# A change to a kernel

A Trainium2 kernel in raw Bass. Each change is traced through the code before it is run; then its result is given, and at the end why.

## The inputs

The reference program's inputs, by name, type and shape:

~~~text
x: float32 [6250, 128]
src: int32 [100000]
dst: int32 [100000]
edge_attr_128: float32 [100000, 128]
edge_attr_64: float32 [100000, 64]
L0_gnn_W: float32 [128, 128]
L0_gnn_att_src: float32 [128]
L0_gnn_att_dst: float32 [128]
L0_gnn_bias: float32 [128]
L0_gnn_We: float32 [64, 128]
L0_gnn_be: float32 [128]
L1_gnn_Wn: float32 [128, 128]
L1_gnn_We1: float32 [128, 128]
L1_gnn_be1: float32 [128]
L1_gnn_We2: float32 [128, 128]
L1_gnn_be2: float32 [128]
L1_gnn_W2: float32 [128, 128]
L1_gnn_b2: float32 [128]
L1_gnn_W3: float32 [128, 128]
L1_gnn_b3: float32 [128]
L2_gnn_W: float32 [128, 128]
L2_gnn_b: float32 [128]
L3_gnn_W1: float32 [128, 128]
L3_gnn_b1: float32 [128]
L3_gnn_W2: float32 [128, 128]
L3_gnn_b2: float32 [128]
~~~

## The kernel

This version passes the check below. Parts that the changes do not touch are left out, as marked.

~~~python
from contextlib import ExitStack
import concourse.bass as bass
from concourse import mybir
F32, BF16, I32, U32 = mybir.dt.float32, mybir.dt.bfloat16, mybir.dt.int32, mybir.dt.uint32
ALU = mybir.AluOpType
ACT = mybir.ActivationFunctionType
AX = mybir.AxisListType
P = 128
N, E, D = 6250, 100000, 128
NB = -(-N // P)
LAST = N - (NB - 1) * P
GRP = 4
STEPS = -(-(E // P + 1 + NB - 1) // GRP) * GRP
TICKS = STEPS // GRP
SG = -(-STEPS // P)
SW = SG * P
EP, EJ = 125, E // 125
LOGN = 17
PLACES = 1 << LOGN
SF = PLACES // P
LOGF = SF.bit_length() - 1
LP = -(-E // SF)
LREST = E - (LP - 1) * SF
NO_NODE = 7000
SRC_BITS, EID_BITS = 13, 17
KEY_BASE = 0x40000000
KEY_MASK = KEY_BASE - 1
PAD_KEY = 0x7F000000
SIGN = 0x80000000
BIG = float(2 ** 100)
LOG2 = 0.6931471824645996
SLOPE = 0.2
EPS = 1e-5
RING = 40
ER = RING // 2
ARENA_WORDS = 29900
COPY_J = 10
class Line:
    def __init__(self, ctx, nc, name):
        self.ctx, self.nc, self.name, self.items, self.phase = ctx, nc, name, [], 0
        self.new_phase()
    def new_phase(self):
        self.sem = self.ctx.enter_context(self.nc.semaphore(f"{self.name}_{self.phase}"))
        self.count, self.phase = 0, self.phase + 1
    def do(self, fn, *after, quiet=False):
        self.items.append((after, fn, None if quiet else (self.sem, 1)))
        if quiet:
            return None
        self.count += 1
        return (self.sem, self.count)
    def dma(self, fn, mark, *after):
        self.items.append((after, fn, (mark[0], 16)))
        return mark
    def play(self, eng):
        self.emit(eng, self.items, {})
    def emit(self, eng, items, seen):
        for after, fn, inc in items:
# ... lines 58 to 73 left out
    def __init__(self, flag, items):
        self.flag, self.items = flag, items
def branch(lines, flag, ready, body):
    kept = []
    for l in lines:
        kept.append((l.items, l.sem, l.count))
        l.items = []
        l.new_phase()
    body()
    for l, (items, sem, count) in zip(lines, kept):
        items.append(((ready,), Branch(flag, l.items), None))
        l.items, l.sem, l.count = items, sem, count
def build_program(nc, A, out):
    with ExitStack() as ctx:
        def sb(name, shape, dt=F32):
            return ctx.enter_context(nc.sbuf_tensor(name, shape, dt))
# ... lines 90 to 103 left out
        def dram(name, shape, dt=F32):
            return nc.dram_tensor(name, shape, dt, kind="Internal").ap()
        def sem(name):
            return ctx.enter_context(nc.semaphore(name))
        bank = [ctx.enter_context(nc.psum_tensor(f"bank{i}", [P, 512], F32)) for i in range(8)]
        V, S, T, G, Y = (Line(ctx, nc, n) for n in ("vector", "scalar", "tensor", "gpsimd", "sync"))
        def barrier(*marks):
            ends = [(l.sem, l.count) for l in (V, S, T, G) if l.count] + list(marks)
            for l in (V, S, T, G, Y):
                l.items.append((tuple(ends), None, None))
            for l in (V, S, T, G):
                l.new_phase()
# ... lines 116 to 127 left out
        ones = sb("ones", [P, P])
        const_done = []
        def c(line, fn, *after):
            t = line.do(fn, *after)
            const_done.append(t)
            return t
        c_iota = c(G, lambda e: e.iota(iota_free[:, :], [[1, P]], base=0, channel_multiplier=0,
# ... lines 135 to 188 left out
        def copy_edge_tile(n):
            i, turn, j = n % 2, n // 2, n * COPY_J
            tile = copy_tile[i]
            free = [(copy_out[i], 16 * turn)] if turn else []
            got = Y.dma(lambda e: e.dma_start(tile[:, :, 0:D], edges[:, j:j + COPY_J, :]),
                        (copy_in[i], 16 * (turn + 1)), *free)
            put = G.do(lambda e: e.tensor_copy(tile[:, :, D].bitcast(U32), copy_dst[:, j:j + COPY_J]),
                       m_index, *free)
            return got, put
        def store_edge_tile(n, got, put):
            i, turn, j = n % 2, n // 2, n * COPY_J
            return Y.dma(lambda e: e.dma_start(edges_dst[:, j:j + COPY_J, :], copy_tile[i][:, :, :]),
                         (copy_out[i], 16 * (turn + 1)), got, put)
        def copy_edges():
            loads = [copy_edge_tile(0)]
            for n in range(n_copy):
                if n + 1 < n_copy:
                    loads.append(copy_edge_tile(n + 1))
                copied.append(store_edge_tile(n, *loads[n]))
                yield
        copied = []
        gat_w = sb_ring("gat_w", [P, D + 2])
# ... lines 211 to 215 left out
        def build_gat_table():
            w0 = S.do(lambda e: e.copy(gat_w[:, 0:D], mats["L0_gnn_W"][:, :]), m_w)
            t = V.do(lambda e: e.tensor_tensor_reduce(out=att_prod[:, :], in0=mats["L0_gnn_W"][:, :],
                                                      in1=rows["L0_gnn_att_src"][:, :], scale=1.0, scalar=0.0,
                                                      op0=ALU.mult, op1=ALU.add, accum_out=gat_w[:, D:D + 1]), m_w)
            t = V.do(lambda e: e.tensor_tensor_reduce(out=att_prod[:, :], in0=mats["L0_gnn_W"][:, :],
                                                      in1=rows["L0_gnn_att_dst"][:, :], scale=1.0, scalar=0.0,
                                                      op0=ALU.mult, op1=ALU.add, accum_out=gat_w[:, D + 1:D + 2]), t)
            z = V.do(lambda e: e.memset(acc[:, NB, :], 0.0))
            z = V.do(lambda e: e.memset(acc[:, 0:NB, D:D + 1], 1.0), z)
            z = V.do(lambda e: e.memset(dst_part[:, NB:NB + 1], 0.0), z)
            sets = [list(range(b, min(b + 3, NB))) for b in range(0, NB, 3)]
            turned_x, evac, prod, kept = {}, {}, {}, {}
            for n in range(len(sets) + 1):
                if n < len(sets):
                    bs = sets[n]
                    for k, b in enumerate(bs):
                        turned_x[n] = T.do(lambda e, b=b, k=k: e.transpose(bank[5][:, k * P:(k + 1) * P], x_sb[:, b, :],
                                                                           ident[:, :]),
                                           m_x, c_ident, *([evac[n - 1]] if n else []), quiet=(k < len(bs) - 1))
                    wid = len(bs) * P
                    evac[n] = S.do(lambda e, n=n, wid=wid: e.copy(xt[n % 2][:, 0:wid], bank[5][:, 0:wid]),
                                   turned_x[n], *([prod[n - 2]] if n > 1 else []))
                if n:
                    n1 = n - 1
                    bs = sets[n1]
                    bk = bank[6 + n1 % 2]
                    for k, b in enumerate(bs):
                        prod[n1] = T.do(lambda e, k=k, n1=n1, bk=bk: e.matmul(
                            bk[:, k * (D + 2):(k + 1) * (D + 2)], xt[n1 % 2][:, k * P:(k + 1) * P], gat_w[:, :],
                            start=True, stop=True), evac[n1], w0, t, *([kept[n1 - 2]] if n1 > 1 else []),
                            quiet=(k < len(bs) - 1))
                    v = bk[:, 0:len(bs) * (D + 2)].rearrange("p (b d) -> p b d", d=D + 2)
                    b0, b1 = bs[0], bs[-1] + 1
                    S.do(lambda e, v=v, b0=b0, b1=b1: e.copy(acc[:, b0:b1, 0:D], v[:, :, 0:D]), prod[n1], z, quiet=True)
                    S.do(lambda e, v=v, b0=b0, b1=b1: e.copy(acc[:, b0:b1, D + 1], v[:, :, D]), quiet=True)
                    kept[n1] = S.do(lambda e, v=v, b0=b0, b1=b1: e.copy(dst_part[:, b0:b1], v[:, :, D + 1]))
            S.dma(lambda e: e.dma_start(gat_table.rearrange("(b p) d -> p b d", p=P), acc[:, 0:NB, :]),
                  m_gat_table, kept[len(sets) - 1], z)
            node_rows_done.append(kept[len(sets) - 1])
            node_rows_done.append(z)
# ... lines 257 to 263 left out
        flip = sb_ring("flip", [P, SF], U32)
        def make_keys(hi, lo, lo_bits, after):
            t = V.do(lambda e: e.memset(keys[0][:, :].bitcast(I32), PAD_KEY), *after)
            k0 = keys[0][0:LP, :]
            t = V.do(lambda e: e.tensor_scalar(k0, hi[:, :], lo_bits, KEY_BASE, ALU.logical_shift_left, ALU.bitwise_or),
                     t, m_list_index)
            return V.do(lambda e: e.tensor_tensor(k0, k0, lo, ALU.bitwise_or), t, c_place)
        def turn_over(src, dst, after):
            v = after
            for h in range(2):
                for q in range(4 * h, 4 * h + 4):
                    t = T.do(lambda e, q=q: e.transpose(bank[3][:, (q % 4) * P:(q % 4 + 1) * P],
                                                        src[:, q * P:(q + 1) * P].bitcast(F32), ident[:, :]),
                             v, c_ident, quiet=(q % 4 != 3))
                v = S.do(lambda e, h=h: e.copy(dst[:, 512 * h:512 * h + 512].bitcast(F32), bank[3][:, :]), t)
            return v
        def sort_keys(t):
            cur = 0
            for k in range(1, LOGN + 1):
                base = place if k == 1 else place_x
                f = V.do(lambda e, k=k, base=base: e.tensor_scalar(
                    flip[:, :], base[:, :], 31 - k, SIGN, ALU.logical_shift_left, ALU.bitwise_and), t, c_px)
                yield
                t = V.do(lambda e, cur=cur: e.tensor_tensor(keys[1 - cur][:, :], keys[cur][:, :], flip[:, :],
                                                            ALU.bitwise_xor), f)
                cur = 1 - cur
                yield
                distances = [1 << j for j in reversed(range(min(k, LOGF)))]
                if k > LOGF:
                    distances = [-(1 << j) for j in reversed(range(k - LOGF))] + distances
                over = False
                for d in distances:
                    if (d < 0) != over:
                        t = turn_over(keys[cur], keys[1 - cur], t)
                        cur, over = 1 - cur, d < 0
                        yield
                    a = keys[cur][:, :].bitcast(F32).rearrange("p (n two m) -> p n two m", two=2, m=abs(d))
                    b = keys[1 - cur][:, :].bitcast(F32).rearrange("p (n two m) -> p n two m", two=2, m=abs(d))
                    V.do(lambda e, a=a, b=b: e.tensor_tensor(b[:, :, 0, :], a[:, :, 0, :], a[:, :, 1, :], ALU.min),
                         t, quiet=True)
                    t = V.do(lambda e, a=a, b=b: e.tensor_tensor(b[:, :, 1, :], a[:, :, 0, :], a[:, :, 1, :], ALU.max), t)
                    cur = 1 - cur
                    yield
            assert cur == 0
            sorted_at.append(t)
        sorted_at = []
        off_bias = sb_ring("off_bias", [P, NB + 1])
        c_ob = c(G, lambda e: e.iota(off_bias[:, :], [[-P, NB + 1]], base=0, channel_multiplier=0,
                                     allow_small_or_imprecise_dtypes=True))
        c_ob = V.do(lambda e: e.tensor_scalar(off_bias[:, :], off_bias[:, :], 0.5, None, ALU.add), c_ob)
        step_no = sb_ring("step_no", [P, SG])
        c_sn = c(G, lambda e: e.iota(step_no[:, :], [[P, SG]], base=0, channel_multiplier=1,
                                     allow_small_or_imprecise_dtypes=True))
        sign_junk = sb_ring("sign_junk", [LP, SF], BF16)
        below = [sb_ring(f"below{k}", [LP, NB + 1]) for k in range(2)]
        offset = sb_ring("offset", [P, NB + 1])
        count = sb_ring("count", [P, NB])
        chunks_i = sb_ring("chunks_i", [P, NB], I32)
        chunks = sb_ring("chunks", [P, NB])
        zeros = sb("zeros", [P, NB + 1])
        c_z = c(V, lambda e: e.memset(zeros[:, :], 0.0))
        chunk_end = sb_ring("chunk_end", [P, NB])
        slack = sb_ring("slack", [P, NB])
        passed = sb_ring("passed", [P, SG, NB])
        passed_w = sb_ring("passed_w", [P, SG, NB])
        blk_col = [sb(f"blk_col{k}", [P, SG]) for k in range(2)]
        start_f = sb_ring("start_f", [P, SG])
        start_u = sb_ring("start_u", [P, SG], U32)
        window = sb_ring("window", [P, SW], U32)
        win_part = flip[:, 0:SW]
        win_f = sb_ring("win_f", [P, SW])
        blk_row = [sb_ring(f"blk_row{k}", [P, SW]) for k in range(2)]
        blk_ints = sb("blk_ints", [33, SW], I32)
        blk_int = [blk_ints[32 * k:32 * k + 1, :] for k in range(2)]
        local = [sb(f"local{k}", [P, SW]) for k in range(2)]
        pick = [sb(f"pick{k}", [P, SW], I32) for k in range(2)]
        def count_below(i, index):
            a = V.do(lambda e: e.memset(below[i][:, 0:1], float(SF)))
            for b in range(1, NB + 1):
                a = S.do(lambda e, b=b: e.activation(sign_junk[:, :], index[:, :], ACT.Sign,
                                                     bias=off_bias[0:LP, b:b + 1], accum_out=below[i][:, b:b + 1]),
                         c_ob, a, m_list_index)
                yield
            counted.append(a)
        counted = []
        def step_table(i, lo_bits, rows_of_table, list_ready, Q):
            blk = blk_col[i]
            mm = T.do(lambda e: e.matmul(bank[3][:, 0:NB + 1], ones[0:LP, :], below[i][:, :], start=True, stop=True),
                      counted[i], *const_done)
            yield
            t = V.do(lambda e: e.tensor_scalar(offset[:, :], bank[3][:, 0:NB + 1], -0.5, float(LP * SF) / 2,
                                               ALU.mult, ALU.add), mm, *table_used)
            t = V.do(lambda e: e.tensor_tensor(count[:, :], offset[:, 1:NB + 1], offset[:, 0:NB], ALU.subtract), t)
            u = V.do(lambda e: e.tensor_scalar(chunks_i[:, :], count[:, :], float(P - 1), None, ALU.add), t)
            u = V.do(lambda e: e.tensor_scalar(chunks_i[:, :], chunks_i[:, :], 7, None, ALU.logical_shift_right), u)
            u = V.do(lambda e: e.tensor_copy(chunks[:, :], chunks_i[:, :]), u)
            w = V.do(lambda e: e.scalar_tensor_tensor(slack[:, :], chunks[:, :], -float(P), count[:, :],
                                                      ALU.mult, ALU.add), u)
            w = V.do(lambda e: e.tensor_tensor_scan(chunk_end[:, :], chunks[:, :], zeros[:, 0:NB], 0.0,
                                                    ALU.add, ALU.add), u, c_z)
            w = V.do(lambda e: e.tensor_tensor(passed[:, :, :], chunk_end[:, :].unsqueeze(1).to_broadcast([P, SG, NB]),
                                               step_no[:, :].unsqueeze(2).to_broadcast([P, SG, NB]), ALU.is_le),
                     w, c_sn)
            r = V.do(lambda e: e.tensor_reduce(blk[:, :], passed[:, :, :], AX.X, ALU.add), w)
            w = V.do(lambda e: e.tensor_tensor(passed_w[:, :, :], passed[:, :, :],
                                               slack[:, :].unsqueeze(1).to_broadcast([P, SG, NB]), ALU.mult), w)
            w = V.do(lambda e: e.tensor_reduce(start_f[:, :], passed_w[:, :, :], AX.X, ALU.add), w)
            w = V.do(lambda e: e.scalar_tensor_tensor(start_u[:, :], step_no[:, :], float(P), start_f[:, :],
                                                      ALU.mult, ALU.add), w)
            m1 = Q.dma(lambda e: e.dma_start(step_block[i].rearrange("(g p) -> p g", p=P), blk[:, :],
                                             allow_slow_non_contiguous=True), (sem(f"blk_out{i}"), 16), r)
            m2 = Q.dma(lambda e: e.dma_start(blk_row[i][:, :], step_block[i].rearrange("(o s) -> o s", o=1)
                                             .to_broadcast([P, SW])), (sem(f"blk_in{i}"), 16), m1)
            m3 = (sem(f"windows{i}"), 16 * SG)
            for g in range(SG):
                G.dma(lambda e, g=g: e.indirect_dma_start(
                    out=window[:, g * P:(g + 1) * P], out_offset=None,
                    in_=sorted_keys[i].rearrange("(n o) -> n o", o=1),
                    in_offset=bass.IndirectOffsetOnAxis(ap=start_u[:, g:g + 1], axis=0)), m3, w, list_ready,
                    *table_used)
            yield
            bi = V.do(lambda e: e.tensor_copy(blk_int[i], blk_row[i][32 * i:32 * i + 1, :]), m2)
            last, got = list(table_used), []
            for part in range(2):
                if part == 0:
                    q = V.do(lambda e: e.tensor_scalar(win_part[:, :], window[:, :], KEY_MASK, lo_bits,
                                                       ALU.bitwise_and, ALU.logical_shift_right), m3, *last)
                else:
                    q = V.do(lambda e: e.tensor_scalar(win_part[:, :], window[:, :], (1 << lo_bits) - 1, None,
                                                       ALU.bitwise_and), m3, *last)
                yield
                q = V.do(lambda e: e.tensor_copy(win_f[:, :], win_part[:, :]), q, *last)
                yield
                for h in range(2):
                    lo, hi = h * 512, min((h + 1) * 512, SW)
                    for g in range(lo // P, hi // P):
                        q2 = T.do(lambda e, g=g: e.transpose(bank[3][:, (g % 4) * P:(g % 4 + 1) * P],
                                                             win_f[:, g * P:(g + 1) * P], ident[:, :]), q)
                    if part == 0:
                        q = V.do(lambda e, lo=lo, hi=hi: e.scalar_tensor_tensor(
                            local[i][:, lo:hi], blk_row[i][:, lo:hi], -float(P), bank[3][:, 0:hi - lo],
                            ALU.mult, ALU.add), q2, m2)
                    else:
                        q = V.do(lambda e, lo=lo, hi=hi: e.tensor_scalar(
                            pick[i][:, lo:hi], bank[3][:, 0:hi - lo], float(rows_of_table - 1), None, ALU.min), q2)
                    got.append(q)
                    yield
                last = [q]
            table_used[:] = last + [bi]
        table_used = []
        def run(generator):
            for _ in generator:
                pass
        ahead = keys[1][0:LP, :]
        z = V.do(lambda e: e.memset(ahead.bitcast(I32), NO_NODE))
        m_ahead = (sem("ahead_loaded"), 32)
        Y.dma(lambda e: e.dma_start(ahead[0:LP - 1, :].bitcast(I32),
                                    A["dst"][1:(LP - 1) * SF + 1].rearrange("(p f) -> p f", f=SF)), m_ahead, z)
        Y.dma(lambda e: e.dma_start(ahead[LP - 1:LP, 0:LREST - 1].bitcast(I32),
                                    A["dst"][(LP - 1) * SF + 1:E].rearrange("(p f) -> p f", p=1)), m_ahead, z)
        descents = sb("descents", [LP, 1])
        unsorted = sb("unsorted", [1, 1], I32)
        q = V.do(lambda e: e.tensor_tensor(flip[0:LP, :].bitcast(F32), list_index["dst"][:, :], ahead, ALU.is_gt),
                 m_ahead, m_list_index)
        q = V.do(lambda e: e.tensor_reduce(descents[:, :], flip[0:LP, :].bitcast(F32), AX.X, ALU.add), q)
        u = T.do(lambda e: e.matmul(bank[3][0:1, 0:1], descents[:, :], ones[0:LP, 0:1], start=True, stop=True),
                 q, *const_done)
        v_flag = V.do(lambda e: e.tensor_scalar(unsorted[:, :], bank[3][0:1, 0:1], FLAG_OFFSET, None, ALU.add), u)
        v_keys = make_keys(list_index["dst"], list_index["src"][:, :], SRC_BITS, [v_flag])
        run(count_below(0, list_index["dst"]))
        branch((V, T, S), unsorted[:, :], v_keys, lambda: run(sort_keys(v_keys)))
        v_list = V.do(lambda e: e.tensor_copy(descents[:, :], descents[:, :]), v_keys)
        l1 = S.dma(lambda e: e.dma_start(sorted_keys[0].rearrange("(p f) -> p f", p=P), keys[0][:, :]),
                   (sem("list0"), 16), v_list)
        run(step_table(0, SRC_BITS, NB * P, l1, S))
        build_gat_table()
        barrier(m_list_index)
        layer0_at = taken[0]
        slot_sem = [sem(f"slot{k}") for k in range(RING)]
        slot_uses = [0] * RING
        gathered = sb_ring("gathered", [P, RING, D + 2])
        hot = [sb_ring(f"hot{k}", [P, GRP, P]) for k in range(2)]
        idle_regs = {}
        def gather(slot, dst, table, index, *after):
            slot_uses[slot] += 1
            return G.dma(lambda e: e.indirect_dma_start(
                out=dst, out_offset=None, in_=table, in_offset=bass.IndirectOffsetOnAxis(ap=index, axis=0)),
                (slot_sem[slot], 16 * slot_uses[slot]), *after)
        def block_registers(which, tick):
            if tick % 4:
                return
            def load(e):
                if "regs" not in idle_regs:
                    idle_regs["regs"] = [e.register(f"block_reg{k}") for k in range(16)]
                    idle_regs["regs"] = [r.__enter__() if hasattr(r, "__enter__") else r for r in idle_regs["regs"]]
                i = tick * GRP
                return e.load(idle_regs["regs"], blk_int[which][:, i:i + 16])
            V.do(load, quiet=True)
        def block_sum(e, i, width):
            b = e.snap(idle_regs["regs"][i % 16], min_val=0, max_val=NB)
            return acc[:, bass.ds(b, 1), 0:width].rearrange("p o d -> p (o d)")
        def pipeline(n, stages, background=()):
            background = list(background)
            stages = sorted(stages, key=lambda s: -s[0])
            for t in range(n + stages[0][0]):
                live = [fn(t - lag) for lag, fn, woven in stages if woven and 0 <= t - lag < n]
                left = [turns for _, turns in background]
                turn = 0
                while live or any(left):
                    live = [g for g in live if next(g, "end") != "end"]
                    turn += 1
                    for k, (gen, _) in enumerate(background):
                        if left[k] and (turn % 3 == 1 or not live):
                            left[k] -= 1
                            next(gen, None)
                for lag, fn, woven in stages:
                    if not woven and 0 <= t - lag < n:
                        fn(t - lag)
            for gen, _ in background:
                for _ in gen:
                    pass
        def lagged(fns):
            return [(k, fn, False) for k, fn in enumerate(fns)]
        SWP = SW + 1
        degree_part = sb_ring("degree_part", [P, SW])
        layer0_only = taken[0]
        pair = sb_ring("pair", [P, 2, SWP])
        self_max = sb_ring("self_max", [P, SW])
        same = sb_ring("same", [P, SW])
        block_hot = window[0:NB + 1, :].bitcast(F32)
        self_logit = sb("self_logit", [P, NB + 1])
        self_tmp = sb("self_tmp", [P, NB + 1])
        part_t = sb_ring("part_t", [NB + 1, 2, P])
        t = V.do(lambda e: e.tensor_copy(self_tmp[:, NB:NB + 1], zeros[:, 0:1]))
        t = V.do(lambda e: e.tensor_tensor(self_tmp[:, 0:NB], acc[:, 0:NB, D + 1], dst_part[:, 0:NB], ALU.add), t)
        t = V.do(lambda e: e.scalar_tensor_tensor(self_logit[:, :], self_tmp[:, :], SLOPE, self_tmp[:, :],
                                                  ALU.mult, ALU.max), t)
        h = V.do(lambda e: e.tensor_scalar(block_hot[:, :], blk_row[0][0:NB + 1, :], iota_part[0:NB + 1, 0:1], None,
                                           ALU.is_equal), t)
        T.do(lambda e: e.transpose(bank[0][0:NB + 1, 0:P], dst_part[:, :], ident[:, :]), quiet=True)
        u = T.do(lambda e: e.transpose(bank[0][0:NB + 1, P:2 * P], self_logit[:, :], ident[:, :]), t)
        v = V.do(lambda e: e.tensor_copy(part_t[:, :, :], bank[0][0:NB + 1, 0:2 * P]
                                         .rearrange("p (a n) -> p a n", a=2)), u)
        half = SW // 2
        for a in range(2):
            for q in range(2):
                u = T.do(lambda e, a=a, q=q: e.matmul(bank[1 + 2 * a + q][:, 0:half], part_t[:, a, :],
                                                      block_hot[:, q * half:(q + 1) * half], start=True, stop=True), v, h)
        V.do(lambda e: e.memset(pair[:, :, 0:1], 0.0), quiet=True)
        for q in range(2):
            V.do(lambda e, q=q: e.tensor_copy(pair[:, 0, 1 + q * half:1 + (q + 1) * half], bank[1 + q][:, 0:half]),
                 u, quiet=True)
            V.do(lambda e, q=q: e.tensor_copy(self_max[:, q * half:(q + 1) * half], bank[3 + q][:, 0:half]), quiet=True)
        V.do(lambda e: e.memset(degree_part[:, :], 0.0), quiet=True)
        w = V.do(lambda e: e.memset(same[:, 0:1], 0.0))
        w = V.do(lambda e: e.tensor_tensor(same[:, 1:SW], blk_row[0][:, 1:SW], blk_row[0][:, 0:SW - 1], ALU.is_equal), w)
        v_prep = V.do(lambda e: e.tensor_scalar(same[:, :], same[:, :], 1.0, 1e30, ALU.subtract, ALU.mult), w)
        barrier()
        HR = 6
# ... lines 523 to 526 left out
        def slots(t):
            return [(t * GRP + s) % RING for s in range(GRP)]
        def landed(t):
            return [landed_at[t * GRP + s] for s in range(GRP)]
        landed_at = {}
        def get(d, t):
            return [d[t]] if t in d else []
        def gat_gather(t):
            for s, slot in enumerate(slots(t)):
                i = t * GRP + s
                landed_at[i] = gather(slot, gathered[:, slot, :], gat_table, pick[0][:, i:i + 1],
                                      m_gat_table, *get(po, t - RING // GRP))
        def gat_hot(t):
            i = t * GRP
            oh[t] = V.do(lambda e: e.tensor_tensor(
                hot_bf[t % HR][:, :, :], iota_free[:, :].unsqueeze(1).to_broadcast([P, GRP, P]),
                local[0][:, i:i + GRP].unsqueeze(2).to_broadcast([P, GRP, P]), ALU.is_equal), *get(hw, t - HR))
            yield
        def gat_mask(t):
            for s in range(GRP):
# ... lines 547 to 559 left out
        def gat_keep(t):
            i = t * GRP
            for s in range(GRP):
                evc[t] = S.do(lambda e, s=s: e.activation(hot_t[t % 2][:, s, :], bank[0][:, :].bitcast(BF16)
                                                          [:, s * P:(s + 1) * P], ACT.Copy,
                                                          accum_out=degree_part[:, i + s:i + s + 1]),
                              tr[t], *get(pc, t - 2), quiet=(s < GRP - 1))
        def gat_max(t):
            i, r = t * GRP, t % 4
            top, logit, new, old, drop = (small[n][:, r, :] for n in ("top", "logit", "new", "old", "drop"))
            adst, run = pair[:, 0, 1 + i:1 + i + GRP], pair[:, 1, 1 + i:1 + i + GRP]
            mx[t] = V.do(lambda e: e.tensor_reduce(top, bank[2][:, :].rearrange("p (s n) -> p s n", s=GRP),
                                                   AX.X, ALU.max), msk[t])
            yield
            q = V.do(lambda e: e.tensor_tensor(logit, top, adst, ALU.add), mx[t])
            yield
            q = V.do(lambda e: e.scalar_tensor_tensor(new, logit, SLOPE, logit, ALU.mult, ALU.max), q)
            yield
            q = V.do(lambda e: e.tensor_tensor(new, new, self_max[:, i:i + GRP], ALU.max), q)
            yield
            q = V.do(lambda e: e.tensor_tensor_scan(run, same[:, i:i + GRP], new, pair[:, 1, i:i + 1],
                                                    ALU.add, ALU.max), q)
            yield
            q = V.do(lambda e: e.tensor_tensor(old, pair[:, 1, i:i + GRP], same[:, i:i + GRP], ALU.add), q)
            yield
            q = V.do(lambda e: e.tensor_tensor(old, old, self_max[:, i:i + GRP], ALU.max), q)
            yield
            drp[t] = V.do(lambda e: e.tensor_tensor(drop, old, run, ALU.subtract), q, *get(scl, t - 4))
            yield
        def gat_pair(t):
            for s in range(GRP):
                i = t * GRP + s
                o = 2 * s
                pc[t] = T.do(lambda e, s=s, i=i, o=o: e.matmul(bank[1][:, o:o + 2], hot_t[t % 2][:, s, :],
                                                               pair[:, :, 1 + i], start=True, stop=True),
                             evc[t], drp[t], *get(ez, t - 1), quiet=(s < GRP - 1))
        def gat_logit(t):
            r, s0 = t % 4, slots(t)[0]
            edge, edge2 = (small[n][:, r, :] for n in ("edge", "edge2"))
            both = bank[1][:, 0:2 * GRP].rearrange("p (s a) -> p s a", a=2)
            q = V.do(lambda e: e.tensor_tensor(edge, both[:, :, 0], gathered[:, s0:s0 + GRP, D + 1], ALU.add),
                     pc[t], *landed(t))
            yield
            q = V.do(lambda e: e.scalar_tensor_tensor(edge2, edge, SLOPE, edge, ALU.mult, ALU.max), q, *get(wt, t - 4))
            yield
            ez[t] = V.do(lambda e: e.tensor_tensor(edge2, edge2, both[:, :, 1], ALU.subtract), q)
            yield
            lg[t] = V.do(lambda e: e.tensor_scalar(edge2, edge2, 0.0, None, ALU.min), ez[t])
            yield
        def gat_weight(t):
            r = t % 4
            weight = small["weight"][:, r, :]
            wt[t] = S.do(lambda e: e.activation(weight, small["edge2"][:, r, :], ACT.Exp), lg[t], *get(hw, t - 4))
            scl[t] = S.do(lambda e: e.activation(small["scale"][:, r, :], small["drop"][:, r, :], ACT.Exp),
                          drp[t], *get(sm, t - 4))
            for s in range(GRP):
                hw[t] = S.do(lambda e, s=s: e.activation(hot[t % 2][:, s, :], hot_bf[t % HR][:, s, :], ACT.Copy,
                                                         scale=weight[:, s:s + 1]),
                             wt[t], *get(po, t - 2), quiet=(s < GRP - 1))
        def sum_place(t, s):
            return bank[4 + 2 * (t % 2) + s // 3][:, (s % 3) * (D + 2):(s % 3) * (D + 2) + D + 1]
        def gat_product(t):
            for s, slot in enumerate(slots(t)):
                o = sum_place(t, s)
                po[t] = T.do(lambda e, s=s, slot=slot, o=o: e.matmul(o, hot[t % 2][:, s, :], gathered[:, slot, 0:D + 1],
                                                                     start=True, stop=True),
                             hw[t], *landed(t), *get(sm, t - 2), quiet=(s < GRP - 1))
        def gat_sum(t):
            block_registers(0, t)
            q = None
            for s in range(GRP):
                i = t * GRP + s
                o = sum_place(t, s)
                def add(e, i=i, o=o, s=s):
                    a = block_sum(e, i, D + 1)
                    return e.scalar_tensor_tensor(a, a, small["scale"][:, t % 4, s:s + 1], o, ALU.mult, ALU.add)
                q = V.do(add, po[t], scl[t], *([q] if q else get(sm, t - 1)))
                yield
            sm[t] = q
        lg = {}
        hi_index = list_index["src"]
        def second_list():
            yield from sort_keys(make_keys(hi_index, place[0:LP, :], EID_BITS, []))
            l2 = Y.dma(lambda e: e.dma_start(sorted_keys[1].rearrange("(p f) -> p f", p=P), keys[0][:, :]),
                       (sem("list1"), 16), sorted_at[-1])
            yield from step_table(1, EID_BITS, E, l2, Y)
        pipeline(TICKS, [(0, gat_gather, False), (1, gat_hot, True), (2, gat_mask, False), (3, gat_keep, False),
                         (3, gat_max, True), (4, gat_pair, False), (5, gat_logit, True), (6, gat_weight, False),
                         (7, gat_product, False), (8, gat_sum, True)],
                 [(count_below(1, hi_index), 1), (copy_edges(), 1), (second_list(), 2)])
        barrier(*copied[-2:])
        taken[0] = 0
        sets = [list(range(b, min(b + GRP, NB))) for b in range(0, NB, GRP)]
        NS = len(sets)
        res = [sb_ring(f"res{k}", [P, GRP, D]) for k in range(4)]
        xb = [sb_ring(f"xb{k}", [P, GRP, D]) for k in range(2)]
        stats = sb("stats", [P, NB, 6])
        moments = sb("moments", [P, NB, 2])
        log_var = sb("log_var", [P, NB])
        rstd = sb("rstd", [P, NB])
        eps_col = sb("eps_col", [P, 1])
        w_eps = V.do(lambda e: e.memset(eps_col[:, :], EPS))
        def span(n):
            return sets[n][0], sets[n][-1] + 1
        class Norm:
            def __init__(self):
                self.mean, self.rs, self.x = {}, {}, {}
            def stats(self, n, after):
                q = after
                for k, b in enumerate(sets[n]):
                    p = V.do(lambda e, k=k, b=b: e.bn_stats(stats[:, b, :], res[n % 4][:, k, :]), q)
                    self.mean[n] = V.do(lambda e, b=b: e.bn_aggr(moments[:, b, :], stats[:, b, :]), p)
            def root(self, n):
                b0, b1 = span(n)
                q = S.do(lambda e: e.activation(log_var[:, b0:b1], moments[:, b0:b1, 1], ACT.Ln, bias=eps_col[:, 0:1]),
                         self.mean[n], w_eps)
                self.rs[n] = S.do(lambda e: e.activation(rstd[:, b0:b1], log_var[:, b0:b1], ACT.Exp, scale=-0.5), q)
            def scale(self, n):
                for k, b in enumerate(sets[n]):
                    self.x[n] = V.do(lambda e, k=k, b=b: e.tensor_scalar(
                        x_sb[:, b, :], res[n % 4][:, k, :], moments[:, b, 0:1], rstd[:, b:b + 1],
                        ALU.subtract, ALU.mult), self.rs[n], quiet=(k < len(sets[n]) - 1))
        class Dense:
            def __init__(self, bank_t, bank_o, buf):
                self.bt, self.bo, self.buf, self.tr, self.ev, self.mm, self.used = bank_t, bank_o, buf, {}, {}, {}, {}
            def turn(self, n, src, *after):
                for k, b in enumerate(sets[n]):
                    self.tr[n] = T.do(lambda e, k=k, b=b: e.transpose(self.bt[n % 2][:, k * P:(k + 1) * P], src(b),
                                                                      ident[:, :]),
                                      *after, *get(self.ev, n - 2), quiet=(k < len(sets[n]) - 1))
            def keep(self, n):
                wid = len(sets[n]) * P
                self.ev[n] = S.do(lambda e: e.copy(self.buf[n % 2][:, 0:wid], self.bt[n % 2][:, 0:wid]),
                                  self.tr[n], *get(self.mm, n - 2))
            def times(self, n, mat, bias_row=None):
                bk = self.bo[n % 2]
                cnt = len(sets[n])
                if bias_row is not None:
                    T.do(lambda e: e.matmul(bk[:, 0:cnt * P], ones[0:1, :],
                                            bias_row[0:1, :].unsqueeze(1).to_broadcast([1, cnt, D]),
                                            start=True, stop=False), *get(self.used, n - 2), quiet=True)
                for k in range(cnt):
                    self.mm[n] = T.do(lambda e, k=k: e.matmul(
                        bk[:, k * P:(k + 1) * P], self.buf[n % 2][:, k * P:(k + 1) * P], mat[:, :],
                        start=bias_row is None, stop=(bias_row is None or k == cnt - 1)),
                        self.ev[n], *get(self.used, n - 2), quiet=(k < cnt - 1))
            def columns(self, n, mat):
                wid = len(sets[n]) * P
                self.mm[n] = T.do(lambda e: e.matmul(self.bo[n % 2][:, 0:wid], mat[:, :], self.buf[n % 2][:, 0:wid],
                                                     start=True, stop=True), self.ev[n], *get(self.used, n - 2))
        inv_den = sb("inv_den", [P, NB])
        q = V.do(lambda e: e.tensor_scalar(inv_den[:, :], acc[:, 0:NB, D], 1e-16, None, ALU.add))
        v_den = V.do(lambda e: e.reciprocal(inv_den[:, :], inv_den[:, :]), q)
        deg_t = sb_ring("deg_t", [P, SG, P])
        group_hot = sb_ring("group_hot", [P, SG, NB])
        inv_sqrt_deg = sb("inv_sqrt_deg", [P, NB])
        for g in range(SG):
            u = T.do(lambda e, g=g: e.transpose(bank[g // 4][:, (g % 4) * P:(g % 4 + 1) * P],
                                                degree_part[:, g * P:(g + 1) * P], ident[:, :]))
        V.do(lambda e: e.tensor_copy(deg_t[:, 0:4, :], bank[0][:, :].rearrange("p (g n) -> p g n", n=P)), u, quiet=True)
        V.do(lambda e: e.tensor_copy(deg_t[:, 4:SG, :], bank[1][:, 0:(SG - 4) * P].rearrange("p (g n) -> p g n", n=P)),
             quiet=True)
        q = V.do(lambda e: e.tensor_tensor(group_hot[:, :, :], blk_col[0][:, :].unsqueeze(2).to_broadcast([P, SG, NB]),
                                           iota_free[:, 0:NB].unsqueeze(1).to_broadcast([P, SG, NB]), ALU.is_equal))
        for g in range(SG):
            u = T.do(lambda e, g=g: e.matmul(bank[2][:, 0:NB], deg_t[:, g, :], group_hot[:, g, :], start=(g == 0),
                                             stop=(g == SG - 1)), q)
        q = S.do(lambda e: e.activation(inv_sqrt_deg[:, :], bank[2][:, 0:NB], ACT.Ln, bias=1.0), u)
        s_deg = S.do(lambda e: e.activation(inv_sqrt_deg[:, :], inv_sqrt_deg[:, :], ACT.Exp, scale=-0.5), q)
        bias_fold, v_folds = {}, []
# ... lines 730 to 756 left out
        def n1_rows(n):
            b0, b1 = span(n)
            wid = (b1 - b0) * P
            row_ready[n] = S.do(lambda e: e.copy(rows_out[n % 2][:, 0:b1 - b0, :],
                                                 dense.bo[n % 2][:, 0:wid].rearrange("p (b d) -> p b d", d=D)),
                                dense.mm[n], *([(rows_sem[n % 2], 16 * (n // 2))] if n > 1 else []))
            dense.used[n] = row_ready[n]
            Y.dma(lambda e: e.dma_start(node_table[0][b0 * P:b1 * P, :].rearrange("(b p) d -> p b d", p=P),
                                        rows_out[n % 2][:, 0:b1 - b0, :]),
                  (rows_sem[n % 2], 16 * (n // 2 + 1)), row_ready[n])
# ... lines 767 to 780 left out
        def cf_edges(t):
            for s in range(GRP):
                i = t * GRP + s
                slot = i % ER
                edge_at[i] = G.dma(lambda e, i=i, slot=slot: e.indirect_dma_start(
                    out=edge_row[:, slot, :], out_offset=None, in_=edge_table,
                    in_offset=bass.IndirectOffsetOnAxis(ap=pick[1][:, i:i + 1], axis=0)),
                    (edge_sem[slot], 16 * (i // ER + 1)), *copied[-2:], *get(tr, t - ER // GRP),
                    *([landed_at[i - ER]] if i >= ER else []))
        def cf_nodes(t):
            for s in range(GRP):
                i = t * GRP + s
                slot = i % RING
                landed_at[i] = gather(slot, gathered[:, slot, 0:D], node_table[0],
                                      edge_row[:, i % ER, D:D + 1].bitcast(I32), edge_at[i], *table_marks,
                                      *get(msg, t - RING // GRP))
        def cf_turn(t):
            for s in range(GRP):
                i = t * GRP + s
                tr[t] = T.do(lambda e, s=s, i=i: e.transpose(bank[t % 2][:, s * P:(s + 1) * P],
                                                             edge_row[:, i % ER, 0:D], ident[:, :]),
                             edge_at[i], *get(ev, t - 2), quiet=(s < GRP - 1))
        def cf_keep(t):
            ev[t] = S.do(lambda e: e.copy(edge_t[t % 2][:, :], bank[t % 2][:, :]), tr[t], *get(hid, t - 2))
        def cf_hidden(t):
            hid[t] = T.do(lambda e: e.matmul(bank[2 + t % 2][:, :], mats["L1_gnn_We1"][:, :], edge_t[t % 2][:, :],
                                             start=True, stop=True), ev[t], *get(sp, t - 2))
        def cf_softplus(t):
            m, bk = magn[t % 2], bank[2 + t % 2]
            q0 = S.do(lambda e: e.activation(m[:, :], bk[:, :], ACT.Abs, bias=be1[:, 0:1]), hid[t], *get(sp, t - 2))
            q = S.do(lambda e: e.activation(m[:, :], m[:, :], ACT.Exp, scale=-1.0), q0)
            q = S.do(lambda e: e.activation(m[:, :], m[:, :], ACT.Ln, bias=1.0), q)
            r = V.do(lambda e: e.tensor_scalar(plus[t % 2][:, :], bk[:, :], be1[:, 0:1], 0.0, ALU.add, ALU.max),
                     q0, *get(fil, t - 2))
            sp[t] = V.do(lambda e: e.tensor_tensor(plus[t % 2][:, :], plus[t % 2][:, :], m[:, :], ALU.add), q, r)
        def cf_filter(t):
            bk = bank[4 + t % 2]
            T.do(lambda e: e.matmul(bk[:, :], ones[0:1, :], bias_fold["L1_gnn_be2"][0:1, :].unsqueeze(1)
                                    .to_broadcast([1, GRP, D]), start=True, stop=False), *get(msg, t - 2), quiet=True)
            for s in range(GRP):
                fil[t] = T.do(lambda e, s=s: e.matmul(bk[:, s * P:(s + 1) * P], plus[t % 2][:, s * P:(s + 1) * P],
                                                      mats["L1_gnn_We2"][:, :], start=False, stop=(s == GRP - 1)),
                              sp[t], quiet=(s < GRP - 1))
        def cf_message(t):
            i, s0 = t * GRP, slots(t)[0]
            msg[t] = V.do(lambda e: e.tensor_tensor(message[t % 2][:, :, :], bank[4 + t % 2][:, :]
                                                    .rearrange("p (s d) -> p s d", s=GRP),
                                                    gathered[:, s0:s0 + GRP, 0:D], ALU.mult),
                          fil[t], *landed(t), *get(po, t - 2))
            yield
            oh[t] = V.do(lambda e: e.tensor_tensor(
                hot[t % 2][:, :, :], iota_free[:, :].unsqueeze(1).to_broadcast([P, GRP, P]),
                local[1][:, i:i + GRP].unsqueeze(2).to_broadcast([P, GRP, P]), ALU.is_equal), *get(po, t - 2))
            yield
        def cf_product(t):
            for s in range(GRP):
                po[t] = T.do(lambda e, s=s: e.matmul(bank[6 + t % 2][:, s * P:(s + 1) * P], hot[t % 2][:, s, :],
                                                     message[t % 2][:, s, :], start=True, stop=True),
                             msg[t], oh[t], *get(sm, t - 2), quiet=(s < GRP - 1))
        def plain_sum(which, po, sm):
            def stage(t):
                block_registers(which, t)
                q = None
                for s in range(GRP):
                    i = t * GRP + s
                    o = bank[6 + t % 2][:, s * P:(s + 1) * P]
                    def add(e, i=i, o=o):
                        a = block_sum(e, i, D)
                        return e.tensor_tensor(a, a, o, ALU.add)
                    q = V.do(add, po[t], *([q] if q else get(sm, t - 1)))
                    yield
                sm[t] = q
            return stage
# ... lines 854 to 874 left out
        def second_times(n, buf, ready, mat, bias_row, done, used):
            cnt = len(sets[n])
            T.do(lambda e: e.matmul(bank[4][:, 0:cnt * P], ones[0:1, :],
                                    bias_row[0:1, :].unsqueeze(1).to_broadcast([1, cnt, D]), start=True, stop=False),
                 *get(used, n - 1), quiet=True)
            for k in range(cnt):
                done[n] = T.do(lambda e, k=k: e.matmul(bank[4][:, k * P:(k + 1) * P], buf[n % 2][:, k * P:(k + 1) * P],
                                                       mat[:, :], start=False, stop=(k == cnt - 1)),
                               ready, quiet=(k < cnt - 1))
        def n2_res(n):
            b0, b1 = span(n)
            wid = (b1 - b0) * P
            res_n[n] = V.do(lambda e: e.scalar_tensor_tensor(
                res[n % 4][:, 0:b1 - b0, :], x_sb[:, b0:b1, :], 2.0,
                bank[4][:, 0:wid].rearrange("p (b d) -> p b d", d=D), ALU.mult, ALU.add), rel_n[n])
            norm.stats(n, res_n[n])
        def n2_rows(n):
            for k, b in enumerate(sets[n]):
                third.used[n] = S.do(lambda e, k=k, b=b: e.activation(
                    acc[:, b, 0:D], bank[6 + n % 2][:, k * P:(k + 1) * P], ACT.Copy, scale=inv_sqrt_deg[:, b:b + 1]),
                    third.mm[n], first.tr[n])
            b0, b1 = span(n)
            Y.dma(lambda e: e.dma_start(node_table[1][b0 * P:b1 * P, :].rearrange("(b p) d -> p b d", p=P),
                                        acc[:, b0:b1, 0:D]), m_t1, third.used[n])
        pipeline(NS, lagged([lambda n: first.turn(n, lambda b: acc[:, b, 0:D]), first.keep,
                      lambda n: first.columns(n, mats["L1_gnn_W2"]), n2_softplus,
                      lambda n: second_times(n, plus, sp_n[n], mats["L1_gnn_W3"], bias_fold["L1_gnn_b3"], rel_n, res_n),
                      n2_res, norm.root, norm.scale,
                      lambda n: third.turn(n, lambda b: x_sb[:, b, :], norm.x[n], *get(third.ev, n - 1)), third.keep,
                      lambda n: third.times(n, gcn_w), n2_rows]))
        barrier()
        def plain_layer(table, ready):
            oh, po, sm = {}, {}, {}
            def fetch(t):
                for s in range(GRP):
                    i = t * GRP + s
                    landed_at[i] = gather(i % RING, gathered[:, i % RING, 0:D], table, pick[0][:, i:i + 1], ready,
                                          *get(po, t - RING // GRP))
            def one_hot(t):
                i = t * GRP
                oh[t] = V.do(lambda e: e.tensor_tensor(
                    hot[t % 2][:, :, :], iota_free[:, :].unsqueeze(1).to_broadcast([P, GRP, P]),
                    local[0][:, i:i + GRP].unsqueeze(2).to_broadcast([P, GRP, P]), ALU.is_equal), *get(po, t - 2))
            def product(t):
                for s, slot in enumerate(slots(t)):
                    po[t] = T.do(lambda e, s=s, slot=slot: e.matmul(
                        bank[6 + t % 2][:, s * P:(s + 1) * P], hot[t % 2][:, s, :], gathered[:, slot, 0:D],
                        start=True, stop=True), oh[t], landed_at[t * GRP + s], *get(sm, t - 2), quiet=(s < GRP - 1))
            pipeline(TICKS, [(0, fetch, False), (1, one_hot, False), (2, product, False), (3, plain_sum(0, po, sm), True)])
        plain_layer(node_table[1], m_t1)
        barrier()
        norm = Norm()
        m_t2 = (sem("table2_out"), 16 * NS)
        def n3_res(n):
            b0, b1 = span(n)
            q = V.do(lambda e: e.tensor_tensor(xb[n % 2][:, 0:b1 - b0, :], x_sb[:, b0:b1, :],
                                               rows["L2_gnn_b"][:, :].unsqueeze(1).to_broadcast([P, b1 - b0, D]),
                                               ALU.add))
            for k, b in enumerate(sets[n]):
                p = V.do(lambda e, k=k, b=b: e.scalar_tensor_tensor(
                    res[n % 4][:, k, :], acc[:, b, 0:D], inv_sqrt_deg[:, b:b + 1], xb[n % 2][:, k, :],
                    ALU.mult, ALU.add), q)
            norm.stats(n, p)
        def n3_rows(n):
            b0, b1 = span(n)
            S.do(lambda e: e.copy(acc[:, b0:b1, 0:D], x_sb[:, b0:b1, :]), norm.x[n])
            Y.dma(lambda e: e.dma_start(node_table[2][b0 * P:b1 * P, :].rearrange("(b p) d -> p b d", p=P),
                                        x_sb[:, b0:b1, :]), m_t2, norm.x[n])
        pipeline(NS, lagged([n3_res, norm.root, norm.scale, n3_rows]))
        barrier()
        plain_layer(node_table[2], m_t2)
        barrier()
        first, norm = Dense(bank[0:2], bank[2:4], xt), Norm()
        act_n, rel_n, res_n = {}, {}, {}
        m_out = (sem("out_written"), 16 * (NS + 0))
        def n4_relu(n):
            wid = len(sets[n]) * P
            act_n[n] = S.do(lambda e: e.activation(plus[n % 2][:, 0:wid], bank[2 + n % 2][:, 0:wid], ACT.Relu,
                                                   bias=cols["L3_gnn_b1"][:, 0:1]), first.mm[n], *get(rel_n, n - 2))
            first.used[n] = act_n[n]
        def n4_res(n):
            b0, b1 = span(n)
            wid = (b1 - b0) * P
            res_n[n] = V.do(lambda e: e.tensor_tensor(
                res[n % 4][:, 0:b1 - b0, :], x_sb[:, b0:b1, :],
                bank[4][:, 0:wid].rearrange("p (b d) -> p b d", d=D), ALU.add), rel_n[n])
            norm.stats(n, res_n[n])
        def n4_store(n):
            b0, b1 = span(n)
            if b1 < NB:
                Y.dma(lambda e: e.dma_start(out[b0 * P:b1 * P, :].rearrange("(b p) d -> p b d", p=P),
                                            x_sb[:, b0:b1, :]), m_out, norm.x[n])
            else:
                assert b1 - b0 == 1
                Y.dma(lambda e: e.dma_start(out[b0 * P:N, :], x_sb[0:LAST, b0, :]), m_out, norm.x[n])
        pipeline(NS, lagged([lambda n: first.turn(n, lambda b: acc[:, b, 0:D]), first.keep,
                      lambda n: first.columns(n, mats["L3_gnn_W1"]), n4_relu,
                      lambda n: second_times(n, plus, act_n[n], mats["L3_gnn_W2"], rows["L3_gnn_b2"], rel_n, res_n),
                      n4_res, norm.root, norm.scale, n4_store]))
        Y.items.append(((m_x, m_w, m_out, m_t1, m_t2, *table_marks, *copied[-2:]), None, None))
        finish(nc, ctx, V, S, T, G, Y)
FLAG_OFFSET = 0.0
def finish(nc, ctx, V, S, T, G, Y):
    block = ctx.enter_context(nc.Block())
    block.vector(V.play)
    block.scalar(S.play)
    block.tensor(T.play)
    block.gpsimd(G.play)
    block.sync(Y.play)
INPUTS = ["x", "src", "dst", "edge_attr_128", "L0_gnn_W", "L0_gnn_att_src", "L0_gnn_att_dst", "L0_gnn_bias",
          "L1_gnn_Wn", "L1_gnn_We1", "L1_gnn_be1", "L1_gnn_We2", "L1_gnn_be2", "L1_gnn_W2", "L1_gnn_b2",
          "L1_gnn_W3", "L1_gnn_b3", "L2_gnn_W", "L2_gnn_b", "L3_gnn_W1", "L3_gnn_b1", "L3_gnn_W2", "L3_gnn_b2"]
def kernel(**inputs):
    import numpy as np
    import concourse.bacc as bacc
    from concourse.bass_utils import run_bass_kernel_spmd as run
    nc = bacc.Bacc("TRN2", target_bir_lowering=False, num_devices=1)
    arrays, args = {}, {}
    for name in INPUTS:
        arrays[name] = np.ascontiguousarray(inputs[name])
        args[name] = nc.dram_tensor(name, arrays[name].shape, mybir.dt.from_np(arrays[name].dtype),
                                    kind="ExternalInput").ap()
    out = nc.dram_tensor("out", (N, D), F32, kind="ExternalOutput").ap()
    build_program(nc, args, out)
    return run(nc, [arrays], core_ids=[0]).results[0]["out"]
~~~

## The check

Each version is built for the chip and then run in the instruction-level simulator with its race detector on. The run must end, and the outputs must be finite and agree with the reference within bounds. A version can fail by a data race, a semaphore race, a deadlock, NaN or inf, wrong values, a read of memory that it has not written, or a refusal by the build. The simulator fills memory that was never written with NaN and refuses most reads of bytes that still belong to an earlier tile.

## Change 1, to the kernel above

~~~diff
--- before.py
+++ after.py
@@ -346,10 +346,10 @@
                 yield
             counted.append(a)
         counted = []
-        def step_table(i, lo_bits, rows_of_table, list_ready, Q):
+        def step_table(i, lo_bits, rows_of_table, list_sorted, list_ready, Q):
             blk = blk_col[i]
             mm = T.do(lambda e: e.matmul(bank[3][:, 0:NB + 1], ones[0:LP, :], below[i][:, :], start=True, stop=True),
-                      counted[i], *const_done)
+                      counted[i], list_sorted, *const_done)
             yield
             t = V.do(lambda e: e.tensor_scalar(offset[:, :], bank[3][:, 0:NB + 1], -0.5, float(LP * SF) / 2,
                                                ALU.mult, ALU.add), mm, *table_used)
@@ -435,7 +435,7 @@
         v_list = V.do(lambda e: e.tensor_copy(descents[:, :], descents[:, :]), v_keys)
         l1 = S.dma(lambda e: e.dma_start(sorted_keys[0].rearrange("(p f) -> p f", p=P), keys[0][:, :]),
                    (sem("list0"), 16), v_list)
-        run(step_table(0, SRC_BITS, NB * P, l1, S))
+        run(step_table(0, SRC_BITS, NB * P, v_list, l1, S))
         build_gat_table()
         barrier(m_list_index)
         layer0_at = taken[0]
@@ -642,7 +642,7 @@
             yield from sort_keys(make_keys(hi_index, place[0:LP, :], EID_BITS, []))
             l2 = Y.dma(lambda e: e.dma_start(sorted_keys[1].rearrange("(p f) -> p f", p=P), keys[0][:, :]),
                        (sem("list1"), 16), sorted_at[-1])
-            yield from step_table(1, EID_BITS, E, l2, Y)
+            yield from step_table(1, EID_BITS, E, sorted_at[-1], l2, Y)
         pipeline(TICKS, [(0, gat_gather, False), (1, gat_hot, True), (2, gat_mask, False), (3, gat_keep, False),
                          (3, gat_max, True), (4, gat_pair, False), (5, gat_logit, True), (6, gat_weight, False),
                          (7, gat_product, False), (8, gat_sum, True)],
@@ -973,7 +973,7 @@
                       n4_res, norm.root, norm.scale, n4_store]))
         Y.items.append(((m_x, m_w, m_out, m_t1, m_t2, *table_marks, *copied[-2:]), None, None))
         finish(nc, ctx, V, S, T, G, Y)
-FLAG_OFFSET = 0.0
+FLAG_OFFSET = 1.0
 def finish(nc, ctx, V, S, T, G, Y):
     block = ctx.enter_context(nc.Block())
     block.vector(V.play)
~~~

### Trace

1. The hunks in order.
 - `step_table` gains a parameter `list_sorted`, and the matmul into `bank[3][:, 0:NB + 1]` gains it as a wait.
 - The first call passes `v_list`.
 - The second call passes `sorted_at[-1]`.
 - `FLAG_OFFSET` goes from 0.0 to 1.0. It is added into `unsorted`, which the V, T and S branch reads.
 No buffer, shape or semaphore is added.

2. Arguments. The new signature is `(i, lo_bits, rows_of_table, list_sorted, list_ready, Q)`. The calls pass `0, SRC_BITS, NB * P, v_list, l1, S` and `1, EID_BITS, E, sorted_at[-1], l2, Y`. Both match. `v_list` is a (sem, count) pair because its `V.do` is not quiet.

3. Which mark is `sorted_at[-1]` in the second call? The branch body runs `sort_keys` at build time and appends a mark on the in-branch V semaphore. `second_list` then finishes its own `yield from sort_keys(...)`, which appends again, before the argument is evaluated. So the mark is the second sort's last `max`, on V's current semaphore, with no barrier in between.

4. The flag. `descents` is summed by the matmul to a count ≥ 0, so `unsorted` was the count and is now the count plus 1, at least 1. The branch test is in left-out lines; on a nonzero or positive test the sort now always runs. Does that change the result? The keys are `KEY_BASE | dst << 13 | src`. Node ids below 6250 fit 13 bits, and the padding value 7000 also fits, giving keys below 0x44000000. `PAD_KEY` 0x7F000000 is a finite float. Sorting keeps the multiset, puts dst in order, and places the 1024 - 672 = 352 padding entries and then the pad rows last. `count_below` reads the index list, not the keys, so the block counts stay right. Order within one dst only reorders a sum.

5. Does the sort hold inside the branch? At k=1, `f` waits v_keys. `flip` was last read by V's descents reduce, earlier on V. The xor writes `keys[1]`, whose old contents (`ahead`) V has already consumed. At k=11 the distances are -1, then 512 to 1: turn over, one pass, turn back. At k=17 they are -64 to -1, then 512 to 1. In `turn_over`, the h=1 transposes wait the h=0 copy, and the following V pass waits the h=1 copy. The old `keys` half is rewritten only after that copy, which itself waits the transposes. PE matmuls complete in program order, and the Vector queue is FIFO, so the quiet operations are covered by the marked ones. The number of flips must be even: `assert cur == 0` holds it at build.

6. PSUM bank 3 entering the branch. T writes `bank[3][0:1, 0:1]` and V reads it for `v_flag`. `make_keys` waits `v_flag`, and each branch entry waits `v_keys`. The first transposes are therefore ordered behind that read.

7. Bank 3 leaving the branch. The step-table matmul waits `counted[0]`, a Sign activation issued on S before the branch. Alone, this says nothing of the last S copies from bank 3. The Trainium skill's PSUM page makes a PE write against a ScalarE read in one bank and quadrant a collision. The new wait on `v_list` answers it: `v_list` follows the branch on V, the last V passes wait the final `turn_over` copy, and the FIFO puts `v_list` behind them. The chain is S copy, V pass, `v_list`, T matmul.

8. Could that wait deadlock? V reaches `v_list` after its branch. Inside it, V needs T and S items that precede T's new wait on T's queue and S's later DMAs. T's in-branch transposes need only V and S in-branch marks and `c_ident`, which is made before the branch. No cycle. In the second call T waits a V pass already emitted, whose inputs were also emitted earlier. No cycle there either.

9. Other consumers after a taken branch. `l1` waits `v_list`, so it reads finished `keys[0]`. The windows wait `l1` through `list_ready`. `win_part` aliases `flip`, but is written by V after the whole sort. `v_list` rewrites `descents`, whose PE reader finished before `v_flag`. `build_gat_table` uses banks 5, 6 and 7, clear of bank 3.

10. Semaphores. `branch` swaps in fresh semaphores for the body and restores sem and count. No printed wait outside uses an in-branch mark, since the second call replaces `sorted_at[-1]`. Counts outside stay the same whichever path runs. How `emit` carries `seen` across the branch is left out and cannot be settled here.

11. Weighing. The riskiest new access is the matmul into bank 3 after a taken sort; the `list_sorted` wait through `v_list` closes it. The forced sort yields an equivalent list, and no cycle or stale read was found. The remaining risk lies in the unseen branch emission. The forecast is a pass.

Verdict before the run: it passes the check (chance of passing: 88 in 100).

### Result

The version passed the check.

## Why change 1 passed

A near version failed with a data race:

~~~text
PsumBankConflict: PSUM bank conflict (core 0): Activation READ(bank3) and the earlier PE WRITE(bank3) both use PSUM bank 3, partitions 0-31, and nothing orders them: the earlier instruction is PE instruction #114 and engine Activation is only synchronized with PE instructions through #113.
Prior Instruction I-51188 :  PE Matmult wait:S[scalar_0]>=49 out=[dt.float32@bank3_set:[[512, 128], [1, 50]]] in=[dt.float32@arena_set+11375:[[29900, 98], [1, 50]], dt.float32@ones_set:[[128, 98], [1, 128]]] start_tensor_calc=True stop_tensor_calc=True tile_size=(128, 128) tile_position=(0, 0)  update:S[tensor_0]++1
[cut]
~~~

From that version to this one:

~~~diff
--- before.py
+++ after.py
@@ -347,8 +347,8 @@
             counted.append(a)
         counted = []
-        def step_table(i, lo_bits, rows_of_table, list_ready, Q):
+        def step_table(i, lo_bits, rows_of_table, list_sorted, list_ready, Q):
             blk = blk_col[i]
             mm = T.do(lambda e: e.matmul(bank[3][:, 0:NB + 1], ones[0:LP, :], below[i][:, :], start=True, stop=True),
-                      counted[i], *const_done)
+                      counted[i], list_sorted, *const_done)
             yield
             t = V.do(lambda e: e.tensor_scalar(offset[:, :], bank[3][:, 0:NB + 1], -0.5, float(LP * SF) / 2,
@@ -436,5 +436,5 @@
         l1 = S.dma(lambda e: e.dma_start(sorted_keys[0].rearrange("(p f) -> p f", p=P), keys[0][:, :]),
                    (sem("list0"), 16), v_list)
-        run(step_table(0, SRC_BITS, NB * P, l1, S))
+        run(step_table(0, SRC_BITS, NB * P, v_list, l1, S))
         build_gat_table()
         barrier(m_list_index)
@@ -643,5 +643,5 @@
             l2 = Y.dma(lambda e: e.dma_start(sorted_keys[1].rearrange("(p f) -> p f", p=P), keys[0][:, :]),
                        (sem("list1"), 16), sorted_at[-1])
-            yield from step_table(1, EID_BITS, E, l2, Y)
+            yield from step_table(1, EID_BITS, E, sorted_at[-1], l2, Y)
         pipeline(TICKS, [(0, gat_gather, False), (1, gat_hot, True), (2, gat_mask, False), (3, gat_keep, False),
                          (3, gat_max, True), (4, gat_pair, False), (5, gat_logit, True), (6, gat_weight, False),
~~~

The easiest place to break is bank 3 just after a taken sort. `turn_over` has S read `bank[3]` with `e.copy(dst[...], bank[3][:, :])`. The next T instruction is the step-table matmul into `bank[3][:, 0:NB + 1]`.

The near version made it wait only `counted[i], *const_done`. `counted[0]` is the 49th Sign activation, issued before the branch. The message prints exactly that: `wait:S[scalar_0]>=49`, an output of 50 columns and inputs on 98 partitions. The Activation read is synchronized with PE only through #113, and the matmul is #114. The read is likely the last `turn_over` copy.

Now `list_sorted` is `v_list`, a V instruction after the branch. The V passes behind the copy wait its mark, so the order is copy, V pass, `v_list`, matmul.

The starting kernel lacks this wait and passes. With `FLAG_OFFSET = 0.0` an already sorted list gives a flag of 0, so the branch is likely skipped. The offset of 1.0 forces the sort. In the second call the pipeline's T stages, which wait later S and V marks, likely gave the order already.

The rule comes from the message, and the Trainium skill's PSUM page states the same collision for a TensorE write and a ScalarE read of one bank and quadrant.

On a chip. No chip run of this version is shown, and a pass in the simulator leaves that open.

The trace in hindsight. The forecast was right. Step 7 decided it: it named the S copies from bank 3, saw that `counted[0]` says nothing about them, and followed the chain through `v_list`. The near version's message confirms that pair of engines and that bank.

Recounted: 1024 - 672 = 352 padding entries; 7000 shifted by 13 under `KEY_BASE` is 0x436B0000, below 0x44000000; at k=17 the distances run -64 to -1, then 512 to 1.

Step 4 rested on the unseen branch test and list padding, and step 10 left `emit` and `seen` open. The pass settles these for the simulated input: no deadlock, no semaphore race and no wrong values. That the sort was really taken is supported by the near version's message: in the printed lines before the barrier, the only S reads of bank 3 are the `turn_over` copies inside the branch, and the descents matmul plus 7 * 2 * 8 = 112 transposes put the step-table matmul at #114.

To carry over. When a change makes a conditional block run, take each PSUM bank that the block reads and check that the first writer of the bank after the block waits a mark that is ordered behind the block's last read of that bank, not one from before the branch.
